# A change to a kernel

A Trainium2 kernel in raw Bass. Each change is traced through the code before it is run; then its result is given, and at the end why.

## The inputs

The reference program's inputs, by name, type and shape:

~~~text
L0_attn_x: float32 [4, 512, 128]
L0_attn_w_qkv: float32 [384, 128]
L0_attn_b_qkv: float32 [384]
L0_attn_w_out: float32 [128, 128]
L0_attn_b_out: float32 [128]
L0_ffn_Wg: float32 [128, 8]
L0_ffn_W1: float32 [8, 128, 256]
L0_ffn_b1: float32 [8, 256]
L0_ffn_W2: float32 [8, 256, 128]
L0_ffn_b2: float32 [8, 128]
L0_c: float32 [4, 128]
L0_wmod: float32 [128, 768]
L1_attn_Wq: float32 [128, 128]
L1_attn_Wk: float32 [128, 128]
L1_attn_Wv: float32 [128, 128]
L1_attn_Wo: float32 [128, 128]
L1_attn_bo: float32 [128]
L1_attn_betas: float32 [1, 4, 1, 1]
L1_attn_mem: float32 [4, 32, 32]
L1_attn_z: float32 [4, 32, 1]
L1_ffn_Wqkv: float32 [6, 128, 3072]
L1_ffn_q_scale: float32 [6, 64]
L1_ffn_k_scale: float32 [6, 64]
L1_ffn_Wo: float32 [6, 1024, 128]
L1_ffn_ln_g: float32 [6, 128]
L1_ffn_ln_b: float32 [6, 128]
L1_ffn_W1: float32 [6, 128, 682]
L1_ffn_b1: float32 [6, 682]
L1_ffn_W2: float32 [6, 341, 128]
L1_ffn_b2: float32 [6, 128]
L1_c: float32 [4, 128]
L1_wmod: float32 [128, 768]
~~~

## The kernel

This version passes the check below. Parts that the changes do not touch are left out, as marked.

~~~python
from contextlib import ExitStack
import numpy as np
import concourse.bass as bass
from concourse import mybir
ALU = mybir.AluOpType
ACT = mybir.ActivationFunctionType
F32 = mybir.dt.float32
F32R = mybir.dt.float32r
BF16 = mybir.dt.bfloat16
AX = mybir.AxisListType
B, S, D = 4, 512, 128
NT = S // 128
DEPTH = 6
HEADS, DH, WIN = 16, 64, 32
DI = 341
FB = 114
# ... lines 17 to 19 left out
class Queues:
# ... lines 21 to 24 left out
        self.part = "front"
    def _queue(self, eng, sem_name, key, fn, waits, inc):
# ... lines 27 to 30 left out
        assert key not in self.done[self.part], key
        need = [self.find(w) for w in waits if w is not None]
        self.done[self.part][key] = (sem_name, self.count[sem_name])
# ... lines 34 to 36 left out
    def op(self, eng, key, fn, *waits):
        self._queue(eng, f"{eng}_{self.part}", key, fn, waits, 1)
    def silent(self, eng, fn):
        self.q[eng].append((fn, [], None, 0))
    def dma(self, key, fn, *waits, slot=0, eng="sp"):
        self._queue(eng, f"dma_{key[0]}_{slot}", key, fn, waits, 16)
    def replay(self, eng, engine, serial=False):
        seen, last = {}, []
        for fn, need, sem_name, inc in self.q[eng]:
# ... lines 46 to 53 left out
            self.issued[sem_name] = self.issued.get(sem_name, 0) + inc
# ... lines 55 to 57 left out
    def run(self, final=()):
# ... lines 59 to 79 left out
def stack_rows(hd):
    m = np.zeros((32, 4, 128), np.float32)
    for s in range(32):
        base, d = 32 * (s // hd) if hd == 8 else 0, s % hd
# ... lines 84 to 87 left out
def position_rows():
    m = np.zeros((4, 32, 2, S), np.float32)
    m[:, 24, 0] = 1
    m[:, 25, 0] = -np.arange(S)
    m[:, 24, 1] = np.arange(S)
    m[:, 25:27, 1] = 1
    return m.reshape(128, 2, S)
def front(nc, ctx, Q, A, bank, C):
    op, dma = Q.op, Q.dma
    ident, ident_h, ones, cst, xT, x1 = (C[k] for k in ("ident", "ident_h", "ones", "cst", "xT", "x1"))
    def sb(name, shape, dt=F32):
        return ctx.enter_context(nc.sbuf_tensor("s_" + name, shape, dt))
    users = {}
    def uses(name, *keys):
        users.setdefault(name, []).extend(keys)
    def after(*names):
        return [k for name in names for k in users.pop(name, [])]
    bank = [b[:] for b in bank[:6]] + [bank[6][:, 0, :], bank[6][:, 1, :]]
    bB, bC, bO = bank[0:2], bank[2:4], bank[4]
    turn = [0]
    def grab():
        turn[0] += 1
        i = 5 + turn[0] % 3
        return bank[i], f"bank{i}"
    pt = [sb(f"fpt{j}", [128, 1280]) for j in range(4)]
    ot = C["tables"][:].rearrange("p i c t d -> p (i c t d)").rearrange("p (b s) -> p b s", b=4)
    count = [0]
    par = {}
    def load(key, shape, src, t=None):
        t = sb(key, shape)[:] if t is None else t
        dma((key, 0), lambda e: e.dma_start(out=t, in_=src))
        return t
# ... lines 120 to 126 stand in the diff
            name, st = f"pt{k % 2}", pt[k % 2][:, 0:w]
            hi = out[0][:, c:c + w]
            dma(("pst", k), lambda e, st=st, c=c, w=w: e.dma_start(out=st, in_=src[:, c:c + w]), *after(name), slot=k % 2)
            done = ("pst", k)
            if scaled:
                op("dve", ("psc", k), lambda e, st=st: e.tensor_scalar(
                    st[:, 0:scaled], st[:, 0:scaled], RS8, None, ALU.mult), ("pst", k))
                done = ("psc", k)
            op("act", ("phi", k), lambda e, st=st, hi=hi: e.copy(hi, st), done)
            if two:
                op("pool", ("plo", k), lambda e, st=st, hi=hi, c=c, w=w: e.tensor_tensor(
                    out[1][:, c:c + w], st, hi.bitcast(F32), ALU.subtract), ("phi", k))
# ... lines 139 to 160 stand in the diff
    wg = load("wg", [128, 8], A["wg"])
    wout = load("wout", [128, 2, 128], A["wout"])
# ... lines 163 to 176 stand in the diff
        dst, name = grab()
        def mods(e):
            for i in range(2):
                for j in range(6):
                    r = e.matmul(dst[:, 24 * i + 4 * j:24 * i + 4 * j + 4], pt[2 + i][:, 128 * j:128 * j + 128],
                                 md[:, 24 + 4 * i:28 + 4 * i], start=(i == 0 and j == 0), stop=True, skip_group_check=True)
            return r
        op("pe", ("md_p", 0), mods, ("md_s", 0), ("wmod", 0), ("wmod", 1), *after(name))
        uses("pt2", ("md_p", 0))
        uses("pt3", ("md_p", 0))
        op("act", ("md_c", 0), lambda e: e.copy(mod[:].rearrange("p a b c -> p (a b c)"), dst[:, 0:48]), ("md_p", 0))
        uses(name, ("md_c", 0))
        op("dve", ("md_1", 0), lambda e: e.tensor_scalar_add(mod[:, :, 1::3, :], mod[:, :, 1::3, :], 1.0), ("md_c", 0))
    def gates():
        g, t, sg = mod[:, :, 2::3, :], md[:, 32:48], md[:, 48:64]
        t, sg = (v.rearrange("p (a b c) -> p a b c", a=2, b=2) for v in (t, sg))
        op("dve", ("md_2", 0), lambda e: e.scalar_tensor_tensor(t, g, -1.0, g, ALU.mult, ALU.max), ("md_c", 0))
        op("dve", ("md_3", 0), lambda e: e.tensor_scalar(sg, g, 0.0, 2.0, ALU.is_ge, ALU.mult), ("md_c", 0))
        op("dve", ("md_4", 0), lambda e: e.tensor_scalar_max(t, t, 0.25), ("md_2", 0))
        op("dve", ("md_5", 0), lambda e: e.scalar_tensor_tensor(g, sg, -1.0, t, ALU.add, ALU.mult), ("md_3", 0), ("md_4", 0))
        for i in range(2):
            op("dve", ("md_6", i), lambda e, i=i: e.tensor_scalar(
                gb0[:, i, :], mod[:, i, 2, :], fcols[:, BO0 + i:BO0 + i + 1], None, ALU.mult), ("md_5", 0), ("fcols", 0))
        op("act", ("gt_e", 0), lambda e: e.activation(gt[:, 0:1], fcols[:, GB:GB + 1], ACT.Exp, scale=-1.0), ("fcols", 0))
        op("dve", ("gt_a", 0), lambda e: e.tensor_scalar_add(gt[:, 1:2], gt[:, 0:1], 1.0), ("gt_e", 0))
        op("dve", ("gt_r", 0), lambda e: e.reciprocal(gt[:, 2:3], gt[:, 1:2]), ("gt_a", 0))
        op("dve", ("gt_1", 0), lambda e: e.tensor_scalar(gt[:, 3:4], gt[:, 2:3], -1.0, 1.0, ALU.mult, ALU.add), ("gt_r", 0))
        op("dve", ("g2", 0), lambda e: e.tensor_copy(C["g2"][:], mod[:, 1, 5, :]), ("md_5", 0))
    def col(layer, j, b):
        return mod[:, layer, j, b:b + 1]
    lx, lq, ly, lt = ([sb(f"ln{i}{s}", [128, S]) for s in range(2)] for i in range(4))
# ... lines 208 to 212 left out
    ring = [[C["wqkv0"][i][:, S * j:S * j + S] for j in range(RING)] for i in range(2)]
# ... lines 214 to 228 left out
    def norm(k, x, xkey, layer, j, b):
        s = 1 if k < 12 and k % 3 == 1 else 0
        lx_, lq_, ly_, lt_ = lx[s], lq[s], ly[s], lt[s]
        scale, bias = col(layer, j + 1, b), col(layer, j, b)
# ... lines 233 to 273 left out
        e.matmul(dst, wh, xh, start=True, stop=False)
        e.matmul(dst, wl, xh, start=False, stop=False)
        return e.matmul(dst, wh, xl, start=False, stop=True)
    def block_of(layer, b, c):
        return ("ring", ring, (4 * b + c) % RING) if layer == 0 else ("ring1", ring1, c)
    def inputs(layer, b):
        k = 4 * layer + b
        n0 = 3 * b + (0, 2)[layer]
# ... lines 282 to 305 left out
        def values():
            wh, wl, wt = par[f"w{layer}"]
            dst, name = grab()
            def mm(e):
                for t in range(NT):
                    s = slice(128 * t, 128 * t + 128)
                    e.matmul(dst[:, s], xh[:, s], wh[:, 256:384], start=(t == 0), stop=False, skip_group_check=True)
                    e.matmul(dst[:, s], xh[:, s], wl[:, 256:384], start=False, stop=False, skip_group_check=True)
                    r = e.matmul(dst[:, s], xl[:, s], wh[:, 256:384], start=False, stop=True, skip_group_check=True)
                return r
# ... lines 316 to 326 left out
        def rows(i, c):
            n = 8 * k + 4 * i + c
            dst, name = grab()
            sl, st = par[f"sel{layer}"]
            rg, blocks, j = block_of(layer, b, c)
            block = blocks[i][j]
            def mm(e):
                a, p = 256 * i, slice(32 * c, 32 * c + 32)
                e.matmul(dst, sl[p, a:a + 128], qs[i][0][p, :], start=True, stop=False)
                return e.matmul(dst, sl[p, a + 128:a + 256], qs[i][1][p, :], start=False, stop=True)
            op("pe", ("rp", n), mm, ("qsh", 2 * k + i), ("qsl", 2 * k + i), *st, *after(name))
            free = after(f"{rg}{i}{j}")
            if layer == 0:
                op("dve", ("ring", n), lambda e: e.tensor_tensor(block[:], dst, tab0[:, i, :], ALU.add), ("rp", n),
                   ("tab0", 0), *free)
                uses("tab0", ("ring", n))
            elif i == 0:
                op("act", ("ring", n), lambda e: e.copy(block[:], dst), ("rp", n), *free)
# ... lines 345 to 349 left out
        return [lambda: proj(0), lambda: proj(1), values] + [
            lambda i=i, c=c: rows(i, c) for c in range(4) for i in range(2)]
    ORDER = list(range(14)) + [16, 14, 15, 17, 18, 19]
    place = {u: k for k, u in enumerate(ORDER)}
# ... lines 354 to 356 left out
            rg, blocks, j = block_of(0, b, c)
            return blocks, rg, j, 32 * i, 32, 32, [("ring", 8 * b + c), ("ring", 8 * b + 4 + c)]
        b = u - 16
        return ring1, "ring1", i, 0, 96, 97, [("ring", 8 * (4 + b) + i), ("ring", 8 * (4 + b) + 4 + i)]
    def maxima(u, i):
        blocks, rg, j, r0, kk, _, keys = geometry(u, i)
        q, kx = blocks[0][j], blocks[1][j]
        rows = slice(r0, r0 + kk)
        s = place[u] % 3
# ... lines 366 to 372 stand in the diff
        def red(t, src, p, *free):
            op("dve", ("mx", n, t), lambda e: e.tensor_reduce(m[:, t, i:i + 1], src, AX.X, ALU.max), ("sp", n, p), *free)
        def p3():
            def mm(e):
                mask(e, bB[0][:, 384:512], True)
                return prod(e, bB[0][:, 0:512], 3)
            op("pe", ("sp", n, 0), mm, *keys, ("tri", 0), ("ident_h", 0), *after("B0"))
            red(3, bB[0][:, 0:512], 0, *(after(f"mx{s}") if i == 0 else []))
        def p02():
            def mm(e):
                mask(e, bB[1][:, 0:128], True)
                mask(e, bB[1][:, 384:512], False)
                prod(e, bB[1][:, 0:128], 0)
                return prod(e, bB[1][:, 128:512], 2)
            op("pe", ("sp", n, 1), mm, *keys, *after("B1"))
# ... lines 388 to 390 left out
        def p1():
            def mm(e):
                mask(e, bB[0][:, 128:256], True)
                return prod(e, bB[0][:, 0:256], 1)
            op("pe", ("sp", n, 2), mm, ("mx", n, 3))
# ... lines 396 to 398 left out
    def max_rows(u):
        s = place[u] % 3
        dst, name = grab()
        def tr(e):
            for t in range(NT):
                r = e.transpose(dst[0:4, 128 * t:128 * t + 128], mx[s][:, t, :], ident[:])
            return r
        op("pe", ("mt", u), tr, *[("mx", 4 * u + i, t) for i in range(4) for t in range(4)], ("ident", 0), *after(name))
        op("act", ("mr", u), lambda e: e.activation(mrow[s], dst[0:4, :], ACT.Copy, scale=-1.0), ("mt", u),
           *after(f"mrow{s}"))
        uses(f"mx{s}", ("mt", u))
        uses(name, ("mr", u))
        if u < 16:
            blocks, rg, j, r0, _, _, keys = geometry(u, 0)
            dma(("mdma", u, 0), lambda e: e.dma_start(out=blocks[0][j][26:128:32, :], in_=mrow[s]), ("mr", u), *keys,
                slot=s, eng="pool")
            uses(f"mrow{s}", ("mdma", u, 0))
        else:
            for i in range(4):
                dma(("mdma", u, i), lambda e, i=i: e.dma_start(out=ring1[0][i][96:97, :], in_=mrow[s][i:i + 1, :]),
                    ("mr", u), *geometry(u, i)[6], slot=3 + i, eng="pool")
                uses(f"mrow{s}", ("mdma", u, i))
    def weights(u, i):
        blocks, rg, j, r0, _, kk, keys = geometry(u, i)
        q, kx = blocks[0][j], blocks[1][j]
        rows = slice(r0, r0 + kk)
# ... lines 425 to 465 stand in the diff
                o, w = SEG[t]
                for i in range(4):
                    x = stat(t, i)
                    r = e.matmul(dst[32 * i:32 * i + x.shape[-1], 128 * t:512], x, pt[i][:, o:o + w],
                                 start=(t == 0), stop=(t == NT - 1), skip_group_check=True)
            return r
        if u < 16:
            op("pe", ("pv", u), lambda e: mm(e, bO, lambda t, i: vp[b % 2][:, t, 4 * (u % 4) + i, :]), *ex, ("v", b),
               *after("O"))
            op("dve", ("oc", u), lambda e: e.tensor_copy(ot[:, u % 4, :], bO), ("pv", u), *after(f"ot{u % 4}"))
            uses(f"vp{b % 2}", ("pv", u))
            uses("O", ("oc", u))
            for i in range(4):
                uses(f"pt{i}", ("pv", u))
        else:
            sums, name = grab()
            op("pe", ("pv", u), lambda e: mm(e, bO, lambda t, i: v1[b % 2][:, t, 32 * i:32 * i + 32]), *ex, ("v", 4 + b),
               *after("O"))
            op("pe", ("pv2", u), lambda e: mm(e, sums, lambda t, i: one32[:]), ("one32", 0), *ex, *after(name))
            op("dve", ("oc_r", u), lambda e: e.reciprocal(aT[1][:], sums), ("pv2", u), *after("aT1"))
            op("dve", ("oc", u), lambda e: e.scalar_tensor_tensor(aT[1][:], bO, gt[:, 3:4], aT[1][:], ALU.mult, ALU.mult),
               ("oc_r", u), ("pv", u), ("gt_1", 0))
            uses(f"v1{b % 2}", ("pv", u))
            uses("O", ("oc", u))
            uses(name, ("oc_r", u))
            for i in range(4):
                uses(f"pt{i}", ("pv2", u))
# ... lines 493 to 496 left out
        dst, name = grab()
# ... lines 498 to 507 left out
    def finish0(b):
        def tile(t):
            dst, name = grab()
            def tr(e):
                for c in range(4):
                    r = e.transpose(dst[:, 128 * c:128 * c + 128], ot[:, c, 128 * t:128 * t + 128], ident[:])
                return r
# ... lines 515 to 524 left out
        def back():
            dst, name = grab()
            def tr(e):
                for t in range(NT):
                    r = e.transpose(dst[:, 128 * t:128 * t + 128], onat[:, t, :], ident[:])
                return r
# ... lines 531 to 542 left out
    def experts(b):
# ... lines 544 to 546 left out
        wm1 = par["wm1"]
        def gate():
            dst, name = grab()
            def mm(e):
                for t in range(NT):
                    r = e.matmul(dst[:, 8 * t:8 * t + 8], hf[:, 128 * t:128 * t + 128], wg[:], start=(t == 0), stop=True,
                                 skip_group_check=True)
                return r
# ... lines 555 to 559 left out
        L, L2, e1, e2, kk, w = g8
        v1_, r1, v2, r2, dd, ex, s1_, s2 = g4
        bc = lambda v: v[:].unsqueeze(2).broadcast_to([128, NT, 8])
# ... lines 563 to 600 left out
        def columns():
            dst, name = grab()
            def tr(e):
                for t in range(NT):
                    r = e.transpose(dst[0:8, 128 * t:128 * t + 128], w[:, t, :], ident[:])
                return r
# ... lines 607 to 610 left out
        def biases():
            dst, name = grab()
            def mm(e):
                for t in range(NT):
                    s = slice(128 * t, 128 * t + 128)
                    r = e.matmul(dst[:, s], scT[:, s], b2e[:], start=(t == 0), stop=True, skip_group_check=True)
                return r
# ... lines 618 to 632 left out
        def down(x):
            n = 16 * b + 2 * x
            dst, name = grab()
            def mm(e):
                for t in range(NT):
                    s = slice(128 * t, 128 * t + 128)
                    for j in range(2):
                        a = slice(256 * x + 128 * j, 256 * x + 128 * j + 128)
                        r = e.matmul(dst[:, s], hr[(n + j) % 4][:, s], wm2[:, a], start=(t == 0 and j == 0), stop=(j == 1),
                                     skip_group_check=True)
                return r
# ... lines 644 to 651 left out
        def total():
            dst, name = grab()
            def tr(e):
                for t in range(NT):
                    r = e.transpose(dst[:, 128 * t:128 * t + 128], acc[:, t, :], ident[:])
                return r
# ... lines 658 to 664 left out
        H = [lambda x=x, j=j: hidden(x, j) for x in range(8) for j in range(2)]
        P = [gate, first, H[0], second, H[1], soft, H[2], columns, H[3], biases]
# ... lines 667 to 675 left out
    ea, eb, ec, ed = em
    def memory(b):
        q = qc[b % 2]
        def reduce_():
            free = after("em")
            op("pool", ("e_c", b), lambda e: e.tensor_scalar(ea[:], q[:], 0.0, -80.0, ALU.min, ALU.max), ("qc", b), *free)
            op("pool", ("e_n", b), lambda e: e.tensor_scalar(eb[:], ea[:], LOG2E, MAGIC, ALU.mult, ALU.add), ("e_c", b),
               *free)
            op("pool", ("e_f", b), lambda e: e.tensor_scalar(ec[:], eb[:], -MAGIC, 1.0, ALU.add, ALU.mult), ("e_n", b),
               *free)
        def rest(i, c):
            def f():
                op("pool", ("e_1", 2 * b + i), lambda e: e.tensor_scalar(ed[:], ec[:], -c, 0.0, ALU.mult, ALU.add),
                   ("e_f", b), *(after("ed") if i == 0 else []))
                op("pool", ("e_2", 2 * b + i), lambda e: e.tensor_tensor(ea[:], ed[:], ea[:], ALU.add), ("e_1", 2 * b + i))
            return f
        def scale():
            op("dve", ("e_s", b), lambda e: e.tensor_scalar(ed[:].bitcast(U32), eb[:].bitcast(U32), 23, None,
                                                            ALU.logical_shift_left), ("e_n", b), ("e_2", 2 * b + 1))
            op("pool", ("e_p", 7 * b), lambda e: e.tensor_scalar(ec[:], ea[:], EC[0], EC[1], ALU.mult, ALU.add),
               ("e_2", 2 * b + 1))
        def poly(i):
            def f():
                op("pool", ("e_x", 6 * b + i), lambda e: e.tensor_tensor(ec[:], ec[:], ea[:], ALU.mult), ("e_p", 7 * b + i))
                op("pool", ("e_p", 7 * b + i + 1), lambda e: e.tensor_scalar(ec[:], ec[:], 1.0, EC[i + 2], ALU.mult, ALU.add),
                   ("e_x", 6 * b + i))
            return f
        def combine():
            op("pool", ("e_y", b), lambda e: e.tensor_tensor(eb[:], ec[:], ed[:], ALU.mult),
               ("e_p", 7 * b + 6), ("e_s", b))
            op("pool", ("e_m", b), lambda e: e.tensor_scalar(ec[:], q[:], 0.0, 0.0, ALU.max, ALU.add), ("e_y", b))
            op("pool", ("e_e", b), lambda e: e.tensor_tensor(eb[:], ec[:], eb[:], ALU.add), ("e_m", b))
            uses(f"qc{b % 2}", ("e_m", b))
        def den():
            dst, name = grab()
            op("pe", ("e_d", b), lambda e: e.matmul(dst, memz[:, 1, :], eb[:], start=True, stop=True), ("e_e", b),
# ... lines 712 to 730 stand in the diff
        def zeros():
            op("pool", ("zero", 0), lambda e: e.memset(stage[0:32, 0:520], 0.0), *after("tab0"))
            for b in range(B):
                for h in range(2):
                    dma(("vpad", b, h), lambda e, b=b, h=h: e.dma_start(
                        out=C["vdram"][b][h][0:32, :], in_=stage[0:32, 0:520]), ("zero", 0), slot=2 * b + h)
            dma(("mask", 0), lambda e: e.dma_start(out=C["mask"][:], in_=A["mask"]))
            dma(("cols", 0), lambda e: e.dma_start(out=C["cols"][:], in_=A["cols"]))
        def load_(c):
            free = [("wlo", c - 1)] if c else [("vpad", b, h) for b in range(B) for h in range(2)]
            dma(("wst", c), lambda e: e.dma_start(out=stage[:], in_=A["wqkv"][0][:, 1024 * c:1024 * c + 1024]), *free)
        def split(c):
            hi, lo = (w[:, 1024 * c:1024 * c + 1024] for w in wq)
            free = after(*[f"ring{i}{j}" for i in range(2) for j in (2 * c, 2 * c + 1)])
            op("act", ("whi", c), lambda e: e.copy(hi, stage[:]), ("wst", c), *free)
            op("pool", ("wlo", c), lambda e: e.tensor_tensor(lo, stage[:], hi.bitcast(F32), ALU.subtract), ("whi", c), *free)
        def load_tables():
            dma(("rope", 0), lambda e: e.dma_start(out=tabs[:, 0], in_=A["rope"]), *after(*[f"ot{c}" for c in range(4)]))
            dma(("qkb", 0), lambda e: e.dma_start(
                out=qkb[:].rearrange("p a b -> p (a b)"), in_=A["qks"][0:1, :].to_broadcast([128, 256])), ("tri", 0))
        def fold():
            op("pool", ("tab", 0), lambda e: e.tensor_tensor(
                tabs[:, 1], tabs[:, 0], qkb[:].unsqueeze(2).broadcast_to([128, 4, NT, 64]), ALU.mult), ("qkb", 0), ("rope", 0))
        def shift():
# ... lines 755 to 759 left out
            op("pool", ("xsb", 0), lambda e: e.tensor_scalar(xsf[64:128, 1:S], x[64:128, 0:S - 1], 1.0, 0.0, ALU.mult,
                                                             ALU.add), ("z", 0), *free)
        def shift_split():
            free = after("hh1")
            op("act", ("xhi", 0), lambda e: e.copy(xs0[0][:], xsf[:]), ("xsa", 0), ("xsb", 0), ("xz", 0), *free)
            op("pool", ("xlo", 0), lambda e: e.tensor_tensor(xs0[1][:], xsf[:], xs0[0][:].bitcast(F32), ALU.subtract),
               ("xhi", 0), *free)
        P = [zeros, load_tables]
        for c in range(3):
            P += [lambda c=c: load_(c), lambda c=c: split(c)]
        return P + [fold, shift, shift_split]
    events = []
    def at(pos, fn):
        events.append((pos, len(events), fn))
# ... lines 774 to 846 stand in the diff
    n = {k: np.asarray(v) for k, v in x.items()}
    A["cT"] = f(np.concatenate([n["L0_c"].T, n["L1_c"].T], 1))
    A["wmod"] = f(np.concatenate([n["L0_wmod"], n["L1_wmod"]], 1))
    b = n["L0_attn_b_qkv"]
    betas = np.repeat(n["L1_attn_betas"].reshape(4), 32)
    b1 = n["L0_ffn_b1"].reshape(8, 2, 128).transpose(2, 0, 1).reshape(128, 16)
    A["fcols"] = f(np.concatenate([b[:128, None], b[128:256, None], n["L0_attn_b_out"][:, None], n["L1_attn_bo"][:, None],
                                   betas[:, None], b1, np.zeros((128, 3), b1.dtype)], 1))
    A["bv"] = f(b[None, 256:])
    A["w0"] = f(n["L0_attn_w_qkv"].T)
    A["w1a"] = f(np.concatenate([n["L1_attn_W" + k].T for k in "qkv"], 1))
    A["wout"] = f(np.stack([n["L0_attn_w_out"].T, n["L1_attn_Wo"].T], 1))
    A["wg"] = f(n["L0_ffn_Wg"])
    A["wm1"] = f(n["L0_ffn_W1"].transpose(1, 0, 2).reshape(128, 2048))
    A["wm2"] = f(n["L0_ffn_W2"].reshape(8, 2, 128, 128).transpose(2, 0, 1, 3).reshape(128, 2048))
    A["b2e"] = f(n["L0_ffn_b2"])
    mz = np.zeros((128, 2, 128), n["L1_attn_mem"].dtype)
    for h in range(4):
        s = slice(32 * h, 32 * h + 32)
        mz[s, 0, s] = n["L1_attn_mem"][h]
        mz[s, 1, s] = n["L1_attn_z"][h]
    A["memz"] = mz
    A["sel0"], A["sel1"] = stack_rows(8), stack_rows(32)
# ... lines 870 to 876 stand in the diff
        Q = Queues(nc, ctx)
        op, dma = Q.op, Q.dma
        def sb(name, shape, dt=F32):
            return ctx.enter_context(nc.sbuf_tensor("s_" + name, shape, dt))
        pair = ctx.enter_context(nc.psum_tensor("pair", [128, 2, 512], F32))
        bank = [ctx.enter_context(nc.psum_tensor(f"bank{i}", [128, 512], F32)) for i in range(6)] + [pair]
        bM = bank[4]
        ident = sb("ident", [128, 128])
        ident_h = sb("ident_h", [128, 128], BF16)
        ones = sb("ones", [128, 128])
        cst = sb("cst", [128, 4])
        xT = sb("xT", [128, B, S])
        x1 = sb("x1", [128, B, S])
        mask = sb("mask", [128, 2, 64])
        cols = sb("cols", [128, 54])
        wqkv0 = [sb(f"wqkv0{p}", [128, 3072], F32R) for p in "hl"]
        xs0 = [sb(f"xs0{p}", [128, S], F32R) for p in "hl"]
        xsf = sb("xsf", [128, S])
        stage = sb("stage", [128, 1024])
        tables = sb("tables", [128, 2, 4, NT, 64])
        qkb = sb("qkb", [128, 4, 64])
        vdram = [[nc.dram_tensor(f"vdram{b}{h}", [32 + S, 520], F32, kind="Internal").ap() for h in range(2)]
                 for b in range(B)]
        g2 = sb("g2", [128, 4])
        dma(("ident", 0), lambda e: e.dma_start(out=ident[:], in_=A["ident"]))
# ... lines 902 to 908 left out
        C = dict(ident=ident, ident_h=ident_h, ones=ones, cst=cst, xT=xT, x1=x1, g2=g2, mask=mask, cols=cols,
# ... lines 910 to 915 left out
        Q.part = "local"
        xo = sb("xo", [128, 2, 4, 128])
        ready = local_transformer(nc, ctx, Q, A, sb, bank, depth, ready, C)
        for b in range(B):
            op("dve", ("fin", b), lambda e, b=b: e.scalar_tensor_tensor(
                x1[:, b, :], xT[:, b, :], g2[:, b:b + 1], x1[:, b, :], ALU.mult, ALU.add), ready[b], ("g2", 0))
            def tr(e, b=b):
                for t in range(NT):
                    i = e.transpose(bank[b][:, 128 * t:128 * t + 128], x1[:, b, 128 * t:128 * t + 128], ident[:])
                return i
# ... lines 926 to 932 left out
def local_transformer(nc, ctx, Q, A, sb, bank, depth, ready, C):
    op, dma = Q.op, Q.dma
    bQ, bK, bT1, bT2, bM, bM2, bP = bank
    bV = bQ
    ident, mask, cols, ones, cst, xT, stage, xsf, qkb, vdram = (
        C[k] for k in ("ident", "mask", "cols", "ones", "cst", "xT", "stage", "xsf", "qkb", "vdram"))
# ... lines 939 to 944 left out
    w1 = [sb(f"w1{p}", [128, 6, FB], F32R) for p in "hl"]
# ... lines 946 to 950 left out
    m1 = [sb(f"m1{i}", [128, 2, 8, 64]) for i in range(2)]
# ... lines 952 to 966 left out
    pt = sb("pt", [128, 4, 128])
    on = sb("on", [128, 8, 64])
    ot = [sb(f"ot{i}", [128, 8, 256]) for i in range(2)]
# ... lines 970 to 986 left out
    def load_block(l, c):
        k = 4 * l + c
        st, src = block(l, c)[:2]
# ... lines 990 to 992 left out
        st, _, (hi, lo), last = block(l, c)
# ... lines 994 to 996 left out
        st, _, (hi, lo), last = block(l, c)
# ... lines 998 to 1026 left out
    def at(n):
        u, r = divmod(n, 8)
        return u // 4, u % 4, r // 2, r % 2, u
    def qkv(n, c):
# ... lines 1031 to 1033 left out
        dst, free = ((bQ, [("vev", n)]), (bK, [V(("m1k", n - 1)), V(("m2k", n - 1))]),
                     (bV, [V(("m1q", n - 1)), V(("m2q", n - 1))]))[c]
        j = slice(1024 * c + 512 * hh, 1024 * c + 512 * hh + 512)
        def mm(e):
            e.matmul(dst[:], xh, wh[:, j], start=True, stop=False)
            e.matmul(dst[:], xh, wl[:, j], start=False, stop=False)
            return e.matmul(dst[:], xl, wh[:, j], start=False, stop=True)
# ... lines 1041 to 1049 left out
    def rotate(n, c):
        l, b, t, hh, u = at(n)
        nm, src = (("q", bQ), ("k", bK))[c]
        T = tab[l % 2]
# ... lines 1054 to 1087 left out
    def values(n):
# ... lines 1089 to 1091 left out
        dma(("vst", n), lambda e: e.dma_start(out=vdram[b][hh][32 + 128 * t:160 + 128 * t, :], in_=vt[i][:].rearrange("p h d -> p (h d)")),
            ("vev", n), ("vone", i), V(("vld", n - 32, 0)), V(("vld", n - 32, 1)), V(("vld", n - 30, 0)), V(("vld", n - 30, 1)),
            slot=n % 4)
    def spread(n):
        l, b, t, hh, u = at(n)
        i = n % 2
        for par in range(2):
            src = bass.AP(vdram[b][hh].tensor, vdram[b][hh].offset + 128 * t * 520 + 260 * par,
                          [[520, 64], [32 * 520, 4], [1, 260]])
            dma(("vld", n, par), lambda e, par=par, src=src: e.dma_start(
                out=vw[i][64 * par:64 * par + 64], in_=src), ("vst", n), V(("vst", n - 2)) if t else None,
                ("vpad", b, hh), V(("pv", n - 2)), slot=2 * (n % 2) + par)
    def trans_q(n):
        def tr(e):
            for j in range(4):
                i = e.transpose(bT1[:, 128 * j:128 * j + 128],
                                m1[n % 2][:, 0, 2 * j:2 * j + 2, :].rearrange("p h d -> p (h d)"), ident[:])
            return i
        op("pe", ("tq", n), tr, ("nrmq", n), V(("oev", n - 3)), ("ident", 0))
        op("act", ("qev", n), lambda e: e.copy(qT[:].rearrange("p a b -> p (a b)"), bT1[:]), ("tq", n), V(("s", n - 1)))
    def trans_k(n):
        l, b, t, hh, u = at(n)
        K, i = kT[hh], (n // 2) % 2
        def tr(e):
            for j in range(4):
                r = e.transpose(bT2[:, 128 * j:128 * j + 128],
                                m1[n % 2][:, 1, 2 * j:2 * j + 2, :].rearrange("p h d -> p (h d)"), ident[:])
            return r
# ... lines 1120 to 1131 left out
    def scores(n):
        l, b, t, hh, u = at(n)
        K = kT[hh][(n // 2) % 2]
        def mm(e):
            for j in range(4):
                for par in range(2):
                    p = slice(64 * par, 64 * par + 64)
                    for w in range(4):
                        i = e.matmul(bP[32 * w:32 * w + 32, par, 64 * j:64 * j + 64], qT[p, j, 32 * w:32 * w + 32],
                                     K[p, j, 32 * w:32 * w + 64], start=(j == 0), stop=True, skip_group_check=True)
            return i
        op("pe", ("s", n), mm, ("qev", n), ("kev", n), ("klk", n), V(("on", n - 2)))
    pv = bP[:, :, 0:256].rearrange("p t (j d) -> p t j d", d=64)
    po = bP[:, :, 0:260].rearrange("p t (j d) -> p t j d", d=65)
    def maxima(n):
        l, b, t, hh, u = at(n)
        i = n % 2
        m = mask[:, 0 if t else 1].unsqueeze(1).unsqueeze(1).broadcast_to([128, 2, 4, 64])
        op("dve", ("pm", n), lambda e: e.tensor_tensor(sd[:], pv, m, ALU.add), ("s", n), ("mask", 0), V(("ex", n - 1)))
        op("dve", ("mx", n), lambda e: e.tensor_reduce(mx[i][:], sd[:], AX.X, ALU.max), ("pm", n), V(("sd", n - 2)))
        op("dve", ("sd", n), lambda e: e.tensor_tensor(
            sd[:], sd[:], mx[i][:].unsqueeze(3).broadcast_to([128, 2, 4, 64]), ALU.subtract), ("mx", n))
# ... lines 1154 to 1158 left out
    def trans_p(n):
        def tr(e):
            for j in range(4):
                r = e.transpose(bT2[:, 128 * j:128 * j + 128],
                                pr[n % 2][:, 2 * j:2 * j + 2, :].rearrange("p h d -> p (h d)"), ident[:])
            return r
        op("pe", ("tp", n), tr, ("ex", n), ("kev", min(n + 1, NS - 1)))
        op("act", ("pev", n), lambda e: e.copy(pt[:].rearrange("p a b -> p (a b)"), bT2[:]), ("tp", n), V(("pv", n - 1)))
    def weigh(n):
        def mm(e):
            for j in range(4):
                for par in range(2):
                    p = slice(64 * par, 64 * par + 64)
                    for w in range(4):
                        i = e.matmul(bP[32 * w:32 * w + 32, par, 65 * j:65 * j + 65], pt[p, j, 32 * w:32 * w + 32],
                                     vw[n % 2][p, w, 65 * j:65 * j + 65], start=(j == 0), stop=True,
                                     skip_group_check=True)
            return i
# ... lines 1177 to 1181 left out
    def trans_o(n):
        l, b, t, hh, u = at(n)
        def tr(e):
            for j in range(4):
                r = e.transpose(bT1[:, 128 * j:128 * j + 128],
                                on[:, 2 * j:2 * j + 2, :].rearrange("p h d -> p (h d)"), ident[:])
            return r
# ... lines 1189 to 1198 left out
    def project(u, half, part):
        k = 2 * u + half
        n0 = 8 * u + 4 * half
        bank_, free = take("a", ("res1", k)) if part == 0 else (bM, None)
        def mm(e):
            for j in (2 * part, 2 * part + 1):
                i = e.matmul(bank_[:, 0:256], wo[:, j, :], ot[k % 2][:, j, :], start=(j == 0), stop=(j == 7))
            return i
# ... lines 1207 to 1252 left out
    def up(u, i):
# ... lines 1254 to 1257 left out
        def mm(e):
            e.matmul(bank_[:m, :], w1[0][:, blk, :m], xn[0][:], start=True, stop=False)
            e.matmul(bank_[:m, :], w1[1][:, blk, :m], xn[0][:], start=False, stop=False)
            return e.matmul(bank_[:m, :], w1[0][:, blk, :m], xn[1][:], start=False, stop=True)
# ... lines 1262 to 1343 left out
    for c in range(-1, NS + 20):
        def place(name):
            for f in plan.pop((c, name), []):
                f()
        n0, n1, n2, n3, nv = c, c - 1, c - 2, c - 3, c + 1
# ... lines 1349 to 1396 left out
def rotary_tables():
# ... lines 1398 to 1402 left out
    base = ((half + np.float32(0.4 * DH)) / np.float32(1.4 * DH)).astype(np.float32)
    power = ((t - np.float32(S // 2)) / np.float32(WIN // 2)).astype(np.float32)
    scale = np.power(base[None, :], power[:, None]).astype(np.float32)
    scale = np.concatenate([scale, scale], -1)
# ... lines 1407 to 1418 left out
def lay_out(x):
    A = {}
# ... lines 1421 to 1426 left out
    w1, b1, w2 = (np.asarray(x["L1_ffn_" + k]) for k in ("W1", "b1", "W2"))
# ... lines 1428 to 1464 left out
~~~

## The check

Each version is built for the chip and then run in the instruction-level simulator with its race detector on. The run must end, and the outputs must be finite and agree with the reference within bounds. A version can fail by a data race, a semaphore race, a deadlock, NaN or inf, wrong values, a read of memory that it has not written, or a refusal by the build. The simulator fills memory that was never written with NaN and refuses most reads of bytes that still belong to an earlier tile.

## Change 1, to the kernel above

~~~diff
--- before.py
+++ after.py
@@ -120,7 +120,7 @@
     def convert(key, src, ncols, two=True, scaled=0):
         out = [sb("f" + key + p, [128, ncols], F32R) for p in ("hl" if two else "h")]
         toks = []
-        for c in range(0, ncols, 1024):
+        def part(c):
             w = min(1024, ncols - c)
             k = count[0]
             count[0] += 1
@@ -139,22 +139,37 @@
             toks.append(("plo", k) if two else ("phi", k))
             uses(name, toks[-1])
         par[key] = out + [toks]
+        return [lambda c=c: part(c) for c in range(0, ncols, 1024)]
     RS8 = float(1.0 / np.sqrt(8.0))
     BQ, BK, BO0, GB, B1M = 0, 1, 2, 4, 5
-    for b in range(B):
-        dma(("xin", b), lambda e, b=b: e.dma_start(
+    def load_x(b):
+        dma(("xin", b), lambda e: e.dma_start(
             out=ot[:, b, :].rearrange("p (t d) -> p t d", d=D), in_=A["x"].rearrange("b (t p) d -> b p t d", p=128)[b]),
             slot=b)
-        if b == 0:
-            cT = load("cT", [128, 8], A["cT"])
-            for i in range(2):
-                dma(("wmod", i), lambda e, i=i: e.dma_start(out=pt[2 + i][:, 0:768], in_=A["wmod"][:, 768 * i:768 * i + 768]),
-                    slot=i)
-            fcols = load("fcols", [128, 24], A["fcols"])
-            convert("w0", A["w0"], 384, scaled=128)
-            convert("sel0", A["sel0"], 512, False)
-            tab0 = load("tab0", [128, 2, S], A["tab0"], C["stage"][:].rearrange("p (i s) -> p i s", i=2))
-            tri32 = load("tri32", [128, 256], A["tri"], C["qkb"][:].rearrange("p a b -> p (a b)"))
+    def transposed(b):
+        dst, name = grab()
+        def tr(e):
+            for t in range(NT):
+                i = e.transpose(dst[:, 128 * t:128 * t + 128], ot[:, b, 128 * t:128 * t + 128], ident[:])
+            return i
+        op("pe", ("xTp", b), tr, ("xin", b), ("ident", 0), *after(name))
+        op("act", ("x0", b), lambda e: e.copy(x1[:, b, :], dst), ("xTp", b))
+        uses(name, ("x0", b))
+        uses(f"ot{b}", ("xTp", b))
+    load_x(0)
+    transposed(0)
+    cT = load("cT", [128, 8], A["cT"])
+    for i in range(2):
+        dma(("wmod", i), lambda e, i=i: e.dma_start(out=pt[2 + i][:, 0:768], in_=A["wmod"][:, 768 * i:768 * i + 768]), slot=i)
+    fcols = load("fcols", [128, 24], A["fcols"])
+    md = sb("md", [128, 64])
+    op("act", ("md_e", 0), lambda e: e.activation(md[:, 0:8], cT[:], ACT.Exp, scale=-1.0), ("cT", 0))
+    for f in convert("w0", A["w0"], 384, scaled=128) + convert("sel0", A["sel0"], 512, False):
+        f()
+    tab0 = load("tab0", [128, 2, S], A["tab0"], C["stage"][:].rearrange("p (i s) -> p i s", i=2))
+    tri32 = load("tri32", [128, 128], A["tri"], C["qkb"][:, 0:2, :].rearrange("p a b -> p (a b)"))
+    for b in range(1, B):
+        load_x(b)
     vrow = sb("vrow", [128, 128])
     dma(("vrow", 0), lambda e: e.dma_start(out=vrow[:], in_=A["bv"].to_broadcast([128, 128])))
     rank = load("rank", [128, 8], A["rank"])
@@ -163,14 +178,12 @@
     b2e = load("b2e", [8, 128], A["b2e"])
     memz = load("memz", [128, 2, 128], A["memz"])
     wm2 = load("wm2", [128, 2048], A["wm2"])
-    tri = sb("tri", [128, 2, 128], BF16)
+    tri = sb("tri", [128, 128], BF16)
     mod = sb("mod", [128, 2, 6, 4])
-    md = sb("md", [128, 64])
     gb0 = sb("gb0", [128, 2, 4])
     bq = sb("bq", [128, 1])
     gt = sb("gt", [128, 4])
     def modulations():
-        op("act", ("md_e", 0), lambda e: e.activation(md[:, 0:8], cT[:], ACT.Exp, scale=-1.0), ("cT", 0))
         op("dve", ("md_a", 0), lambda e: e.tensor_scalar_add(md[:, 8:16], md[:, 0:8], 1.0), ("md_e", 0))
         op("dve", ("md_r", 0), lambda e: e.reciprocal(md[:, 16:24], md[:, 8:16]), ("md_a", 0))
         op("dve", ("md_s", 0), lambda e: e.tensor_tensor(md[:, 24:32], cT[:], md[:, 16:24], ALU.mult), ("md_r", 0))
@@ -366,7 +379,7 @@
         m = mx[s]
         n = 4 * u + i
         def mask(e, dst, start):
-            e.matmul(dst, ident_h[:], tri[:, 0, :], start=start, stop=False, skip_group_check=True)
+            e.matmul(dst, ident_h[:], tri[:], start=start, stop=False, skip_group_check=True)
         def prod(e, dst, t):
             return e.matmul(dst, q[rows, 128 * t:128 * t + 128], kx[rows, 0:128 * t + 128], start=False, stop=True,
                             skip_group_check=True)
@@ -425,41 +438,38 @@
         n = 4 * u + i
         p = pt[i]
         md_ = [("mdma", u, 0 if u < 16 else i)]
-        def mask(e, dst, start):
-            e.matmul(dst, ident_h[:], tri[:, 1, :], start=start, stop=False, skip_group_check=True)
-        def prod(e, dst, t):
-            return e.matmul(dst, kx[rows, 128 * t:128 * t + 128], q[rows, 128 * t:512], start=False, stop=True,
+        def prod(e, dst, t, start=True):
+            return e.matmul(dst, kx[rows, 128 * t:128 * t + 128], q[rows, 128 * t:512], start=start, stop=True,
                             skip_group_check=True)
         def ex(s, dst, src, *free):
             op("act", ("ex", n, s), lambda e: e.activation(dst, src, ACT.Exp), ("st", n, s), *free)
+        def causal(s, v, *made):
+            v = v.rearrange("p (a b) -> p a b", a=2)[:, :, 0:128]
+            op("pool", ("cs", n, s), lambda e: e.affine_select(
+                out=v, in_=v, pattern=[[0, 2], [1, 128]], compare_op=ALU.is_ge, fill=0.0, base=0, channel_multiplier=-1),
+                *made)
         def p0():
-            def mm(e):
-                mask(e, bC[0][:, 0:128], True)
-                return prod(e, bC[0][:, 0:512], 0)
-            op("pe", ("st", n, 0), mm, *keys, *md_, *after("C0"), ("tri", 0), ("ident_h", 0))
+            op("pe", ("st", n, 0), lambda e: prod(e, bC[0][:, 0:512], 0), *keys, *md_, *after("C0"))
             ex(0, p[:, 0:512], bC[0][:, 0:512], *after(f"pt{i}"))
         def p13():
             def mm(e):
-                mask(e, bC[1][:, 0:128], True)
-                mask(e, bC[1][:, 384:512], False)
                 prod(e, bC[1][:, 0:384], 1)
-                return prod(e, bC[1][:, 384:512], 3)
+                return prod(e, bC[1][:, 384:512], 3, False)
             op("pe", ("st", n, 1), mm, *md_, *after("C1"))
             ex(1, p[:, 512:1024], bC[1][:, 0:512])
+            causal(0, p[:, 0:1024], ("ex", n, 0), ("ex", n, 1))
             uses("C1", ("ex", n, 1))
         def p2():
-            def mm(e):
-                mask(e, bC[0][:, 0:128], True)
-                return prod(e, bC[0][:, 0:256], 2)
-            op("pe", ("st", n, 2), mm, ("ex", n, 0))
+            op("pe", ("st", n, 2), lambda e: prod(e, bC[0][:, 0:256], 2), ("ex", n, 0))
             ex(2, p[:, 1024:1280], bC[0][:, 0:256])
+            causal(1, p[:, 896:1152], ("ex", n, 1), ("ex", n, 2))
             uses("C0", ("ex", n, 2))
             for w in range(2):
                 uses(f"{rg}{w}{j}", ("st", n, 2))
         return [p0, p13, p2]
     SEG = ((0, 512), (512, 384), (1024, 256), (896, 128))
     def weigh(u):
-        ex = [("ex", 4 * u + i, j) for i in range(4) for j in range(3)]
+        ex = [("cs", 4 * u + i, j) for i in range(4) for j in range(2)]
         b = u // 4 if u < 16 else u - 16
         def mm(e, dst, stat):
             for t in range(NT):
@@ -712,19 +722,21 @@
                ("memz", 0), *after(name))
             op("act", ("e_g", b), lambda e: e.activation(ed[:], dst, ACT.Identity, bias=cst[:, 2:3]), ("e_d", b),
                ("cst", 2), ("e_y", b))
-            op("dve", ("e_r", b), lambda e: e.reciprocal(ec[:], ed[:]), ("e_g", b), ("e_e", b))
+            for h in range(2):
+                r = slice(256 * h, 256 * h + 256)
+                op("dve", ("e_r", b, h), lambda e, r=r: e.reciprocal(ec[:, r], ed[:, r]), ("e_g", b), ("e_e", b))
             uses(name, ("e_g", b))
         def num():
             dst, name = grab()
             op("pe", ("e_b", b), lambda e: e.matmul(dst, memz[:, 0, :], eb[:], start=True, stop=True), ("e_e", b),
                *after(name))
             op("dve", ("e_o", b), lambda e: e.scalar_tensor_tensor(ea[:], dst, gt[:, 2:3], ec[:], ALU.mult, ALU.mult),
-               ("e_b", b), ("e_r", b), ("e_p", 7 * b + 6))
+               ("e_b", b), ("e_r", b, 0), ("e_r", b, 1), ("e_p", 7 * b + 6))
             uses(name, ("e_o", b))
         def add():
             op("dve", ("e_t", b), lambda e: e.tensor_tensor(aT[1][:], ea[:], aT[1][:], ALU.add), ("e_o", b), ("oc", 16 + b))
             uses("em", ("e_t", b), ("e_b", b))
-            uses("ed", ("e_r", b))
+            uses("ed", ("e_r", b, 0), ("e_r", b, 1))
         return [reduce_, rest(0, LN2H), rest(1, LN2L), scale] + [poly(i) for i in range(6)] + [combine, den, num], add
     def preload():
         stage, wq, xs0, xsf, tabs, qkb = (C[k] for k in ("stage", "wqkv0", "xs0", "xsf", "tables", "qkb"))
@@ -774,73 +786,68 @@
     def spread(pieces, a, b):
         for i, f in enumerate(pieces):
             at(a + (b - a) * (i + 0.5) / len(pieces), f)
-    LAG = 6
-    PRE, PRE2 = 80, 104
-    base = lambda u: {18: 76, 19: 96}.get(u, 4 * place[u])
+    T = dict(LAG=6.0, sp0=0.0, sp1=0.12, sp2=0.35, st0=0.5, st1=0.62, st2=0.85, mt=3.92, pv=3.96)
+    for k, u in enumerate(ORDER):
+        T[f"u{u}"] = {18: 76.0, 19: 96.0}.get(u, 4.0 * k)
+    for b in range(1, B):
+        T[f"ba{b}"], T[f"bb{b}"], T[f"bc{b}"] = 16 * b - 15, 16 * b - 9, 16 * b + 1
+    for b, (m0, m1, n0, n1, r0, r1, e0, e1, f0, f1) in enumerate(TIMES):
+        T.update({f"ma{b}": m0, f"mb{b}": m1, f"na{b}": n0, f"nb{b}": n1, f"ra{b}": r0, f"rb{b}": r1, f"ea{b}": e0, f"eb{b}": e1,
+                  f"fa{b}": f0, f"fb{b}": f1})
+    T.update(pa=80.0, pb=104.0)
+    T.update(OVER)
+    LAG = T["LAG"]
+    base = lambda u: T[f"u{u}"]
     for u in ORDER:
         for i in range(4):
             g = base(u) + i
-            for p, f in zip((0.0, 0.12, 0.35), maxima(u, i)):
+            for p, f in zip((T["sp0"], T["sp1"], T["sp2"]), maxima(u, i)):
                 at(g + p, f)
-            for p, f in zip((0.5, 0.62, 0.85), weights(u, i)):
+            for p, f in zip((T["st0"], T["st1"], T["st2"]), weights(u, i)):
                 at(g + LAG + p, f)
-        at(base(u) + 3.92, lambda u=u: max_rows(u))
-        at(base(u) + 3.96 + LAG, lambda u=u: weigh(u))
-    ends = [base(4 * b + 3) + 4 + LAG for b in range(B)]
-    def transposed(b):
-        dst, name = grab()
-        def tr(e):
-            for t in range(NT):
-                i = e.transpose(dst[:, 128 * t:128 * t + 128], ot[:, b, 128 * t:128 * t + 128], ident[:])
-            return i
-        op("pe", ("xTp", b), tr, ("xin", b), ("ident", 0), *after(name))
-        op("act", ("x0", b), lambda e: e.copy(x1[:, b, :], dst), ("xTp", b))
-        uses(name, ("x0", b))
-        uses(f"ot{b}", ("xTp", b))
+        at(base(u) + T["mt"], lambda u=u: max_rows(u))
+        at(base(u) + T["pv"] + LAG, lambda u=u: weigh(u))
     def before(b):
         return norm(3 * b, x1[:, b, :], ("x0", b), 0, 0, b) + inputs(0, b)
     def middle(b):
         return finish0(b) + norm(3 * b + 1, x1[:, b, :], ("x_a", b), 0, 3, b) + experts(b)
-    transposed(0)
+    P = before(0)
+    P[0]()
+    op("act", ("tri", 0), lambda e: e.copy(tri[:], tri32), ("tri32", 0))
     modulations()
     op("dve", ("bq", 0), lambda e: e.tensor_scalar(bq[:], fcols[:, BQ:BQ + 1], RS8, None, ALU.mult), ("fcols", 0))
-    op("act", ("tri", 0), lambda e: e.copy(tri[:].rearrange("p a b -> p (a b)"), tri32[:]), ("tri32", 0))
-    for f in before(0):
+    for f in P[1:6]:
         f()
-    for b in range(1, B):
-        transposed(b)
-    gates()
-    convert("wm1", A["wm1"], 2048)
-    convert("w1", A["w1a"], 384)
-    convert("sel1", A["sel1"], 512, False)
+    for i in (7, 8):
+        P[i]()
+    at(0.5, lambda: transposed(1))
+    at(1.02, P[6])
+    for c in range(1, 4):
+        spread(P[2 * c + 7:2 * c + 9], 4 * c - 3, 4 * c - 1)
+    for b in range(2, B):
+        at(1.02 + b, lambda b=b: transposed(b))
+    at(4.5, gates)
+    spread(convert("wm1", A["wm1"], 2048) + convert("w1", A["w1a"], 384) + convert("sel1", A["sel1"], 512, False), 4, 10)
     for b in range(1, B):
         P = before(b)
-        a = base(4 * b) - 15
-        spread(P[:7], a, a + 6)
-        spread(P[7:], a + 6, a + 16)
-    free0 = a + 16
-    free1 = 0
+        spread(P[:7], T[f"ba{b}"], T[f"bb{b}"])
+        spread(P[7:], T[f"bb{b}"], T[f"bc{b}"])
     for b in range(B):
-        u = 16 + b
-        a = max(ends[b], free1)
-        free1 = a + 16
-        spread(middle(b), a, free1)
+        spread(middle(b), T[f"ma{b}"], T[f"mb{b}"])
         P = norm(3 * b + 2, x1[:, b, :], ("y_e", b), 1, 0, b) + inputs(1, b)
-        a = max(free1, free0)
-        spread(P[:7], a, a + 5)
-        r = max(a + 5, base(u - 1) + LAG + 1 if b else 0)
-        free0 = r + 4
-        spread(P[7:], r, free0)
-        assert base(u) >= r + 1
+        spread(P[:7], T[f"na{b}"], T[f"nb{b}"])
+        spread(P[7:], T[f"ra{b}"], T[f"rb{b}"])
         mem, add = memory(b)
-        spread(mem, max(a + 5, base(u - 1) + LAG + 5 if b else 0), base(u) + LAG + 4)
+        spread(mem, T[f"ea{b}"], T[f"eb{b}"])
         P = [add, lambda b=b: project(1, b, ("e_t", b))] + norm(12 + b, x1[:, b, :], ("x_a", 4 + b), 1, 3, b)
-        a = base(u) + 4 + LAG
-        spread(P, a, a + 4)
-    spread(preload(), PRE, PRE2)
+        spread(P, T[f"fa{b}"], T[f"fb{b}"])
+    spread(preload(), T["pa"], T["pb"])
     for pos, i, f in sorted(events, key=lambda v: v[:2]):
         f()
     return {b: ("z", b) for b in range(B)}
+OVER = {}
+TIMES = [(22, 38, 49, 54, 54, 58, 54, 66, 66, 70), (38, 54, 58, 63, 63, 67, 67, 78, 78, 82),
+         (54, 70, 70, 75, 75, 79, 79, 86, 86, 90), (74, 90, 90, 95, 95, 99, 95, 106, 106, 110)]
 def front_arrays(x):
     A = {}
     f = lambda v: np.ascontiguousarray(v)
@@ -870,7 +877,7 @@
     A["tab0"] = position_rows()
     A["rank"] = top2_ranks()
     i, j = np.arange(128)[:, None], np.arange(128)[None, :]
-    A["tri"] = f(np.concatenate([np.where(j > i, -1e30, 0), np.where(i > j, -1e30, 0)], 1).astype(np.float32))
+    A["tri"] = f(np.where(j > i, -1e30, 0).astype(np.float32))
     return A
 def build(nc, A, out, depth=DEPTH):
     with ExitStack() as ctx:
~~~

### Trace

1. Hunks in order.
- `convert` now returns closures that run `part(c)` later. It touches `pt[0]`, `pt[1]` and the semaphores `dma_pst_0`/`dma_pst_1`.
- `load_x`/`transposed` are moved up, and the x loads for b=1..3 come after the small loads. `md` and `md_e` come earlier. `tri32` is 128 columns in half of `qkb`.
- `tri` shrinks to [128,128]; `maxima` uses `tri[:]`.
- `weights` drops its masks on `bC`; Pool `affine_select` ops `("cs", n, s)` zero part of `pt[i]`; `weigh` waits on `cs`.
- `e_r` is split into halves, with keys of three parts.
- The schedule is read from `T`, `TIMES`, `OVER`. Conversion of wm1, w1, sel1 is spread over positions 4 to 10.
- `A["tri"]` keeps only the `j > i` part.

2. The `tri` hunks. The load has shape [128,128] from `qkb[:, 0:2, :]`, which is 2*64=128 columns, and `A["tri"]` is [128,128]. The writer `("tri", 0)` waits `("tri32", 0)`. The later `qkb` load waits `("tri", 0)`. The shapes agree. PE readers in `maxima` `p3` wait `("tri", 0)`.

3. `md_e` reads `cT` after `("cT", 0)`, and `md_a` waits `("md_e", 0)`. `md` is now allocated before first use, and nothing else writes columns 0:8.

4. Do the x transposes still precede their readers? `transposed(0)` is immediate. `transposed(1)` is at 0.5, and `before(1)` begins at `ba1` = 1 (first piece 1 + 6*0.5/7 = 1.43). `transposed(2)` is at 3.02 against 17, and `transposed(3)` at 4.02 against 33. `ot1`'s first other writer is `("oc", 1)` through `after("ot1")`, from `weigh(1)` at 4+3.96+6 = 13.96. `uses(f"ot{b}", ("xTp", b))` is registered by then.

5. Piece indices of `before(0)`: `inputs` ends with 3+8 pieces. With the printed slices, rows pairs are P[7:9], then `2c+7:2c+9` for c=1..3 gives 9:11, 11:13, 13:15. This fits four norm pieces and P[6] = `values`; the norm list is left out. Rows for c=1 land at 1.5 and 2.5, before `maxima(1, 0)` at 4. `values` at 1.02 precedes `weigh(0)` at 9.96.

6. The mask by `affine_select`: value is `j - p`, kept where >= 0, else 0. The tile of `st` has keys on partitions and queries on columns, so key <= query is kept. `p[:, 0:1024]` splits into 2 x 512, giving 0:128 (t=0) and 512:640 (t=1). `p[:, 896:1152]` splits into 2 x 128, giving 896:1024 (t=3) and 1024:1152 (t=2). These match `SEG`. The operands are SBUF, so Pool may take them. cs0 waits ex 0 and 1; cs1 waits ex 1 and 2; `pv` waits both, so every ex is covered.

7. Start flags: in `p13`, t=1 writes 0:384 with start=True, and t=3 writes 384:512 with start=False. The bits of the bank were cleared by the first, so t=3 overwrites. `p0` and `p2` each start the bank, and `p2` waits `("ex", n, 0)`. The Trainium skill's PSUM page describes exactly this clear of the whole 2 KiB bank.

8. Can the unmasked exponential overflow? `position_rows` gives q row 24 = 1, k row 24 = arange, q row 25 = -arange, k row 25 = 1, hence a term k - q. At key 127, query 0 the exponent is 127 plus the score difference, with the maximum taken only over causal keys. For modest scores this is above fp32's limit near 88.7, so Exp gives inf in `pt`. `affine_select` then replaces those elements. Inf therefore probably appears on the way in layer 0, though not in `pv`. It first occurs at `ex(0, ...)` of n=0. Whether the check flags an intermediate inf is not printed. This stands as a possible second fault.

9. Who owns `pt[0]` and `pt[1]` while converting? The closures number 2 (wm1) + 1 (w1, 384 columns) + 1 (sel1, 512) = 4. `spread(..., 4, 10)` puts them at 4.75, 6.25, 7.75, 9.25. `count` is 0 for w0, 1 for sel0, so these are k=2, 3, 4, 5, with `pt[k % 2]`: pt0, pt1, pt0, pt1.

10. Running the events by hand on `pt0`.
- 4.75: pst 2 pops `after("pt0")` (plo 0), then `uses("pt0", plo 2)`.
- 6.25: pst 3 on pt1, then `uses("pt1", plo 3)`.
- 6.5: `weights(0, 0)` `p0` runs `ex(0, p[:, 0:512], ..., *after("pt0"))`, which pops plo 2. No `uses("pt0", ...)` follows before pst 4's `*after(name)` at 7.75.
- 7.5: `weights(0, 1)` pops plo 3 from pt1.
- 7.75: pst 4, `dma(("pst", k), ... out=st ..., *after(name), slot=k % 2)`, finds `after("pt0")` empty. It writes `pt[0][:, 0:384]` with no wait.

11. Does anything else order pst 4? On SP the earlier stage loads wait only plo 0 and phi 1. Neither covers plo 2, ("ex", 0, 0), ("cs", 0, 0) or ("pv", 0). `("ex", 0, 0)` writes `pt[0][:, 0:512]` on ACT, waiting only `("st", 0, 0)` and plo 2, not pst 4. ACT order puts phi 4 behind ex 0, but that orders the copy and not the DMA. The DMA can land while wm1's first half is being copied by `phi 2` or subtracted by `plo 2`, or on top of the exponentials. The DMA page says two DMAs on a queue are not ordered without a semaphore wait, so pst 2 against pst 4 is also unordered on the same bytes. `replay` lines 46 to 53 and 55 to 57 are left out and may add waits on a shared semaphore; that would not order pst 4 behind ex 0 or pv 0.

12. The same happens at 9.25: pst 5 writes `pt[1][:, 0:512]` after ex of n=1 popped its users, before `weigh(0)` reads it. In the former code all conversions ran before any event, so every stage read was still listed in `users`.

13. A side effect is that pst 2 and pst 4 share `dma_pst_0`, and phi 2's wait for pst 2 could be met partly by increments from pst 4. This is a semaphore race in the same spot, unless the unseen replay lines forbid it.

14. `e_r` halves: `e_o` waits both, and `uses("ed", ...)` lists both. Columns 0:256 and 256:512 cover `ec`. This one is sound.

15. Weighing. The certain fault is pst 4 and pst 5 writing attention's `pt` tiles while `users` is empty: no semaphore path puts the DMA behind `ex`/`cs`/`pv`, nor behind plo 2. The shared-count fault and the inf from unmasked Exp come behind it; the inf depends on what the check inspects. The forecast is that the race detector should report unordered accesses to `pt[0]` first.

Verdict before the run: it fails with a data race (chance of passing: 4 in 100).

### Result

The version failed with a data race.

~~~text
RaceCondition: Single-core race (core 0)
WRITE(s_fpt0) without proper synchronization with prior op WRITE(s_fpt0) that updates dma_pst_0 to 32, but this WRITE only waited on dma_pst_0 >= 16. Both are SDMA packets (numbered per (queue, engine) ring, over the whole run, in the order their producers registered them): prior is packets on HWDGE queue of SP (qSPDynamicHW) engines 0,1,2,3,4,5,6,7,8,9,10,11,12,13,14,15 (#20 on engine 0); current is packets on HWDGE queue of SP (qSPDynamicHW) engines 0,1,2,3,4,5,6,7,8,9,10,11,12,13,14,15 (#22 on engine 0): same ring (engine 0), but no packet from #20 up to (not including) #22 carries DMB or W [cut]
Prior Instruction I-6325 :  SP DMACopy wait:S[pool_front]>=7 out=[dt.float32@s_fpt0_set:[[1280, 128], [1, 1024]]] in=[dt.float32@in_wm1_dram_set:[[2048, 128], [1, 1024]]] queue=qSPDynamicHW mode=Copy oob_is_err=True cce_op=AluOpType.bypass single_packet=False ant_dge_precooked=True  update:S[dma_pst_0]+=16
Current Instruction I-6328 :  SP DMACopy out=[dt.float32@s_fpt0_set:[[1280, 128], [1, 384]]] in=[dt.float32@in_w1a_dram_set:[[384, 128], [1, 384]]] queue=qSPDynamicHW mode=Copy oob_is_err=True cce_op=AluOpType.bypass single_packet=False ant_dge_precooked=True  update:S[dma_pst_0]+=16
~~~

## Trying a fix

Step 10 found it: I-6325 is pst 2, raising dma_pst_0 to 32; I-6328 is pst 4, without a wait. All four conversions must precede position 6.5. Likewise, layer 0's late rows at 5.5 to 10.5 follow proj(0) of b=1 at 4.86, which likely rewrites qs.

~~~diff
--- before.py
+++ after.py
@@ -824,9 +824,9 @@
     at(1.02, P[6])
     for c in range(1, 4):
-        spread(P[2 * c + 7:2 * c + 9], 4 * c - 3, 4 * c - 1)
+        spread(P[2 * c + 7:2 * c + 9], c, c + 1)
     for b in range(2, B):
         at(1.02 + b, lambda b=b: transposed(b))
     at(4.5, gates)
-    spread(convert("wm1", A["wm1"], 2048) + convert("w1", A["w1a"], 384) + convert("sel1", A["sel1"], 512, False), 4, 10)
+    spread(convert("wm1", A["wm1"], 2048) + convert("w1", A["w1a"], 384) + convert("sel1", A["sel1"], 512, False), 4, 6)
     for b in range(1, B):
         P = before(b)
~~~

Conversions now fall at 4.25, 4.75, 5.25 and 5.75, so pst 4 waits for plo 2, pst 5 for plo 3, and the first exponentials pop plo 4 and phi 5. The rows end at 3.75, before proj(0) of b=1. No memory is added. The main remaining risk is step 8's infinite intermediate before affine_select, together with buffer reuse in left-out lines. Chance of passing: 66 in 100.

The patched version produced NaN or inf.

~~~text
NonfiniteError: dt.float32@bank2_set:[[512, 128], [1, 512]]_acted has 750 nonfinite elements, 1.1444091796875%
~~~

### A second try, on top of the first

The first race no longer shows; the run now meets the fault step 8 suspected. bank2 is bC[0], and the 750 nonfinite elements follow Exp. Its diagonal block lost the mask, leaving key minus query up to 127 plus a score difference, while the subtracted maximum covers only causal keys. Fp32 Exp overflows near 88.7. A block has 741 pairs at distance 90 or more and 39 at exactly 89, matching 750 with small score differences. The affine_select runs after Exp, too late to keep its result finite. A repair must bound the exponent earlier. Pool cannot reach PSUM, so VectorE clamps it in ex, the one place through which p0, p13 and p2 all pass. Causal exponents are near zero or below, so a clamp at 80 leaves them alone and keeps masking on Pool.

~~~diff
--- before.py
+++ after.py
@@ -443,5 +443,6 @@
                             skip_group_check=True)
         def ex(s, dst, src, *free):
-            op("act", ("ex", n, s), lambda e: e.activation(dst, src, ACT.Exp), ("st", n, s), *free)
+            op("dve", ("cl", n, s), lambda e: e.tensor_scalar(src, src, 80.0, None, ALU.min), ("st", n, s))
+            op("act", ("ex", n, s), lambda e: e.activation(dst, src, ACT.Exp), ("cl", n, s), *free)
         def causal(s, v, *made):
             v = v.rearrange("p (a b) -> p a b", a=2)[:, :, 0:128]
~~~

Each score block now passes from st through cl to ex, so Exp sees at most 80 and stays finite, and the unwanted values become zero afterwards. The next matmul in bank2 still waits for ex. VectorE gains 240 ordered increments and no memory. Remaining risks are the untested affine_select, and races over left-out buffers later in the new schedule. Chance of passing: 66 in 100.

The patched version passed the check.

The last run confirms that both faults are gone in the check (not run on a chip). The patch cures them and keeps Pool's masking, but puts a VectorE operation over every column between each `st` and `ex`; clamping only the 128-column diagonal blocks should do (not run), since every other column is causal. The clamp serves the check's finiteness rule: `affine_select` already put zeros in place of the masked infinities, and no run shows that they reached an output. "All four conversions must precede position 6.5" is too strong: those on `pt1` have until 7.5, and a load issued after `weigh(0)` at 9.96 and before the tile's next pop (10.5 for `pt0`, 11.5 for `pt1`) would find `("pv", 0)` in the list and wait for it. The `qs` rewrite was a guess at left-out lines, and no run tested the row move alone.

## Why change 1 failed

The deciding rule is the DMA page's, and the message applies it: being on one queue does not order two DMAs, and the ordering a kernel author has is a wait on the first one's completion. In the first passing kernel the conversions ran inline before any event.

A chip could be harmed: by the DMA page the two writes are not ordered, and pst 4 waits for neither `phi 2` nor `plo 2`, so these can read bytes of the later load, and the load can also overwrite exponentials that `("pv", 0)` reads (not run).

The second fault has another rule: replacing a value after `Exp` does not keep `Exp` itself finite, and the check counts nonfinite elements in that result. To pass this check, the exponent has to be bounded beforehand. Before the change, the additive -1e30 of `tri[:, 1, :]` did this inside PSUM.

The trace in hindsight. Steps 9 to 11 decided the first fault: the four positions, the pop at 6.5, and pst 4 left with an empty list. The reported pair is pst 2 against pst 4, which step 11 named beside the attention accesses.

Step 5 assumed four norm pieces and step 11 left the replay lines open. The message settles the latter, since I-6328 carries no wait. The shared-semaphore doubt of step 13 and the pt1 case of step 12 were not reported separately; the new window removes both.

Step 8 was right about the inf and left open whether the check looks at intermediate values. The first try's run answered that it does. The patched version bounds the exponent and passes.

To carry over. When a buffer's free list is popped as work is issued, and loads are moved into a schedule with another user of that buffer, list every pop and registration by position. Check that no load falls between another user's pop and its next registration, unless the load's own waits cover that user's accesses and the popped ones. When a mask moves from before an exponential to after it, and intermediate values must be finite, make sure that the unmasked exponents are bounded.
